# A change to a kernel

A Trainium2 kernel in Tile for eight cores. Each change is traced through the code before it is run; then its result is given, and at the end why.

## The inputs

From the reference program:

~~~python
kernel_name = 'mk_cond_seq_d2_seqx_r2_06de17'
~~~

The reference program's inputs, by name, type and shape, before any split over the cores:

~~~text
x: bfloat16 [8, 512, 512]
cond_2048: bfloat16 [8, 1024]
mask_BxSx1_fk1: bfloat16 [8, 512, 1]
L0_cond_ln_w: bfloat16 [512]
L0_cond_ln_b: bfloat16 [512]
L0_cond_Wq: bfloat16 [512, 512]
L0_cond_bq: bfloat16 [512]
L0_cond_Wk: bfloat16 [512, 512]
L0_cond_bk: bfloat16 [512]
L0_cond_Wv: bfloat16 [512, 512]
L0_cond_bv: bfloat16 [512]
L0_cond_W_emb: bfloat16 [1024, 1024]
L0_cond_b_emb: bfloat16 [1024]
L0_cond_ln2_w: bfloat16 [512]
L0_cond_ln2_b: bfloat16 [512]
L0_cond_W_out: bfloat16 [512, 512]
L0_cond_b_out: bfloat16 [512]
L1_cond_ln_g: bfloat16 [512]
L1_cond_ln_b: bfloat16 [512]
L1_cond_ada_w: bfloat16 [1536, 1024]
L1_cond_ada_b: bfloat16 [1536]
L1_cond_in_proj_w: bfloat16 [2048, 512]
L1_cond_conv_w: bfloat16 [1024, 4]
L1_cond_conv_b: bfloat16 [1024]
L1_cond_x_proj_w: bfloat16 [96, 1024]
L1_cond_dt_proj_w: bfloat16 [1024, 64]
L1_cond_dt_proj_b: bfloat16 [1024]
L1_cond_A_log: bfloat16 [1024, 16]
L1_cond_D_param: bfloat16 [1024]
L1_cond_out_proj_w: bfloat16 [512, 1024]
~~~

## The kernel

This version passes the check below.

~~~python
import concourse.bass as bass
import concourse.tile as tile
from concourse import mybir
from concourse.masks import make_identity
BF = mybir.dt.bfloat16
F32 = mybir.dt.float32
AF = mybir.ActivationFunctionType
ALU = mybir.AluOpType
AX = mybir.AxisListType
ET = mybir.EngineType
CORES = ("core_a", "core_b", "hbm")
EPS = 1e-5
N = 16
HALF = 256
NSPLIT = 3
NDA = 6
SET_EXP = "natural_log_exp_and_others"
def input_shard_spec():
    return {
        "x": (CORES, None, None),
        "cond_2048": (CORES, None),
        "mask_BxSx1_fk1": (CORES, None, None),
    }
def kernel(tc: tile.TileContext, ins: dict, outs: list) -> None:
    nc = tc.nc
    engines = {ET.Activation, ET.PE, ET.DVE, ET.Pool, ET.SP}
    with tc.sbuf_pool(name="keep", bufs=1) as keep, tc.tile_pool(name="dr", bufs=1, space=bass.MemoryType.DRAM) as dr:
        with tc.sbuf_pool(name="early", bufs=1) as early, tc.psum_pool(name="ps", bufs=8) as ps:
            with tc.manual_schedule(engines=engines):
                env = front(tc, nc, ins, keep, early, ps, dr)
        with (
            tc.sbuf_pool(name="late", bufs=1, reuse_waits="tile") as late,
            tc.psum_pool(name="ps2", bufs=1, reuse_waits="tile") as ps2,
        ):
            with tc.manual_schedule(engines=engines):
                back(tc, nc, outs[0], keep, late, ps2, dr, env)
class Env:
    pass
def front(tc, nc, ins, keep, early, ps, dr):
    V, S, G, PE, SY = nc.vector, nc.scalar, nc.gpsimd, nc.tensor, nc.sync
    def mm_tile(shape, dt=F32, name="mm"):
        return ps.tile(shape, dt, name=name, tag="mm", bufs=7)
    x_sb = early.tile([128, 4, 512], BF, name="x_sb")
    x_ap = ins["x"].rearrange("b (i p) d -> p (b i) d", p=128)
    for i in range(4):
        (SY if i % 2 == 0 else S).dma_start(out=x_sb[:, i, :], in_=x_ap[:, i, :])
    rows_a = early.tile([16, 128], BF, name="rows_a")
    def vec_rows(eng, dst, nm):
        eng.dma_start(out=dst, in_=ins[nm].rearrange("(r f) -> r f", f=128))
    def row(nm, name, eng, lo=0, hi=512):
        t = early.tile([1, hi - lo], BF, name=name)
        eng.dma_start(out=t[:], in_=ins[nm][lo:hi].rearrange("(o f) -> o f", o=1))
        return t
    def load_w(nm, eng, kt, f):
        t = early.tile([128, kt, f], BF, name="w_" + nm)
        eng.dma_start(out=t[:], in_=ins[nm].rearrange("(k p) f -> p k f", p=128))
        return t
    vec_rows(SY, rows_a[0:4, :], "L0_cond_ln_w")
    vec_rows(S, rows_a[4:8, :], "L0_cond_ln_b")
    S.preload_act_table_set(SET_EXP)
    SY.dma_start(out=rows_a[8:16, :], in_=ins["cond_2048"].rearrange("b (r f) -> (b r) f", f=128))
    wk = load_w("L0_cond_Wk", SY, 4, 512)
    kv_rows = early.tile([2, 512], BF, name="kv_rows")
    kb_rows = early.tile([2, 512], BF, name="kb_rows")
    warm = early.tile([128, 512], BF, name="warm")
    V.memset(warm[:], 0.0)
    V.memset(kv_rows[:], 1.0)
    V.memset(kb_rows[:], 1.0)
    mrow = early.tile([1, 512], BF, name="mrow")
    mcol_bf = early.tile([128, 4], BF, name="mcol_bf")
    G.dma_start(out=mrow[:], in_=ins["mask_BxSx1_fk1"].rearrange("b t o -> (b o) t"))
    G.dma_start(out=kb_rows[1:2, :], in_=ins["L0_cond_bk"].rearrange("(o f) -> o f", o=1))
    G.dma_start(out=mcol_bf[:], in_=ins["mask_BxSx1_fk1"].rearrange("b (i p) o -> p (b i o)", p=128))
    wv = load_w("L0_cond_Wv", SY, 4, 512)
    bvB = early.tile([128, 512], BF, name="bvB")
    SY.dma_start(out=bvB[:], in_=ins["L0_cond_bv"][0:512].partition_broadcast(128))
    wq = load_w("L0_cond_Wq", SY, 4, 512)
    convw = early.tile([128, 8, 4], BF, name="convw")
    SY.dma_start(out=convw[:], in_=ins["L1_cond_conv_w"].rearrange("(e p) j -> p e j", p=128))
    bq_row = row("L0_cond_bq", "bq_row", SY)
    row_specs = [("L0_cond_b_emb", 8), ("L0_cond_ln2_w", 4), ("L0_cond_ln2_b", 4), ("L1_cond_ln_g", 4),
                 ("L1_cond_ln_b", 4), ("L1_cond_ada_b", 12), ("L1_cond_conv_b", 8), ("L1_cond_D_param", 8)]
    nb = sum(r for _, r in row_specs)
    rows_b = early.tile([nb, 128], BF, name="rows_b")
    off_b, o = {}, 0
    for nm, r in row_specs:
        off_b[nm] = (o, o + r)
        o += r
    for nm, _ in row_specs:
        vec_rows(SY, rows_b[off_b[nm][0]:off_b[nm][1], :], nm)
    wemb = load_w("L0_cond_W_emb", SY, 8, 1024)
    bo_row = row("L0_cond_b_out", "bo_row", SY)
    wout0 = load_w("L0_cond_W_out", SY, 4, 512)
    alog = early.tile([128, 8, N], BF, name="alog")
    SY.dma_start(out=alog[:], in_=ins["L1_cond_A_log"].rearrange("(e p) n -> p e n", p=128))
    dtw_n = early.tile([128, 8, 64], BF, name="dtw_n")
    SY.dma_start(out=dtw_n[:], in_=ins["L1_cond_dt_proj_w"].rearrange("(e p) r -> p e r", p=128))
    dtwT = keep.tile([97, 1024], BF, name="dtwT")
    V.memset(dtwT[64:96, :], 0.0)
    SY.dma_start(out=dtwT[96:97, :], in_=ins["L1_cond_dt_proj_b"].rearrange("(o f) -> o f", o=1))
    gate_row = early.tile([1, 512], BF, name="gate_row")
    SY.dma_start(out=gate_row[:], in_=ins["L1_cond_ada_b"][1024:1536].rearrange("(o f) -> o f", o=1))
    adaT = early.tile([128, 8, 1024], BF, name="adaT")
    adaG = early.tile([128, 8, 512], BF, name="adaG")
    SY.dma_start_transpose(out=adaT[:], in_=ins["L1_cond_ada_w"][0:1024, :])
    SY.dma_start_transpose(out=adaG[:], in_=ins["L1_cond_ada_w"][1024:1536, :])
    winT = keep.tile([128, 4, 2048], BF, name="winT")
    SY.dma_start_transpose(out=winT[:, :, 0:1024], in_=ins["L1_cond_in_proj_w"][0:1024, :])
    xpT = keep.tile([128, 8, 96], BF, name="xpT")
    SY.dma_start_transpose(out=xpT[:], in_=ins["L1_cond_x_proj_w"][:, :])
    SY.dma_start_transpose(out=winT[:, :, 1024:2048], in_=ins["L1_cond_in_proj_w"][1024:2048, :])
    ident = keep.tile([128, 128], BF, name="ident")
    make_identity(nc, ident[:])
    nhalf = keep.tile([128, 4], F32, name="nhalf")
    V.memset(nhalf[:], -0.5)
    eps_c = keep.tile([128, 1], F32, name="eps_c")
    V.memset(eps_c[:], EPS)
    ones_row = early.tile([1, 128], BF, name="ones_row")
    V.memset(ones_row[:], 1.0)
    ind2 = early.tile([128, 2], BF, name="ind2")
    V.memset(ind2[:], 0.0)
    V.memset(ind2[0:64, 0:1], 1.0)
    V.memset(ind2[64:128, 1:2], 1.0)
    att_bd = early.tile([128, 4, 128], BF, name="att_bd")
    G.memset(att_bd[:], 0.0)
    mcol = early.tile([128, 4], F32, name="mcol")
    G.tensor_copy(out=mcol[:], in_=mcol_bf[:])
    G.tensor_scalar(out=kv_rows[0:1, :], in0=mrow[:], scalar1=-1.0, scalar2=1.0e6, op0=ALU.add, op1=ALU.mult)
    xin = keep.tile([128, 8, 515], BF, name="xin")
    G.memset(xin[:, :, 0:3], 0.0)
    xd = keep.tile([97, 512], BF, name="xd")
    G.memset(xd[96:97, :], 1.0)
    pw = ps.tile([128, 512], F32, name="pw", tag="pw", bufs=1)
    def fill(n):
        for _ in range(n):
            PE.matmul(pw[:, 0:448], lhsT=warm[:, 0:128], rhs=warm[:, 0:448], start=True, stop=True)
    fill(10)
    def stats(src, name):
        st = early.tile([128, 6], F32, name=name + "_st", tag="st", bufs=4)
        V.bn_stats(out=st[:], in_=src)
        mv = early.tile([128, 2], F32, name=name + "_mv", tag="mv", bufs=8)
        V.bn_aggr(out=mv[:], in_=st[:])
        return mv
    def rstd_act(mv, name):
        r = early.tile([128, 1], F32, name=name + "_r", tag="rstd", bufs=8)
        S.activation(out=r[:], in_=mv[:, 1:2], func=AF.Ln, bias=eps_c[:])
        S.activation(out=r[:], in_=r[:], func=AF.Exp, scale=-0.5)
        return r
    def rstd_pool(mv, name):
        r = early.tile([128, 1], F32, name=name + "_r", tag="rstd", bufs=8)
        V.tensor_scalar_add(out=mv[:, 1:2], in0=mv[:, 1:2], scalar1=EPS)
        G.tensor_tensor(out=r[:], in0=mv[:, 1:2], in1=nhalf[:, 0:1], op=ALU.pow)
        return r
    def hat(dst, src, mv, r):
        V.tensor_scalar(out=dst, in0=src, scalar1=mv[:, 0:1], scalar2=r[:], op0=ALU.subtract, op1=ALU.mult)
    xhat = early.tile([128, 4, 512], BF, name="xhat", tag="t2")
    xnT = early.tile([128, 4, 512], BF, name="xnT")
    pend = []
    for i in range(4):
        mv = stats(x_sb[:, i, :], f"ln1_{i}")
        pend.append((mv, rstd_act(mv, f"ln1_{i}")))
        if i >= 1:
            hat(xhat[:, i - 1, :], x_sb[:, i - 1, :], *pend[i - 1])
    hat(xhat[:, 3, :], x_sb[:, 3, :], *pend[3])
    pa = mm_tile([128, 16], BF, name="pa")
    PE.transpose(out=pa[:], in_=rows_a[:], identity=ident[0:16, 0:16])
    cols_a = keep.tile([128, 16], F32, name="cols_a")
    S.copy(out=cols_a[:], in_=pa[:])
    pts = [mm_tile([128, 512], BF, name="pt") for k in range(4)]
    for i in range(4):
        for k in range(4):
            PE.transpose(out=pts[k][:, i * 128:(i + 1) * 128], in_=xhat[:, i, k * 128:(k + 1) * 128], identity=ident[:])
        fill(3 if i < 3 else 4)
    for k in range(4):
        if k % 2 == 0:
            S.activation(out=xnT[:, k, :], in_=pts[k][:], func=AF.Identity, scale=cols_a[:, k:k + 1], bias=cols_a[:, 4 + k:5 + k])
        else:
            V.tensor_scalar(out=xnT[:, k, :], in0=pts[k][:], scalar1=cols_a[:, k:k + 1], scalar2=cols_a[:, 4 + k:5 + k],
                            op0=ALU.mult, op1=ALU.add)
    cnd = cols_a[:, 8:16]
    sg = keep.tile([128, 8], F32, name="sg")
    S.activation(out=sg[:], in_=cnd, func=AF.Exp, scale=-1.0)
    V.tensor_scalar_add(out=sg[:], in0=sg[:], scalar1=1.0)
    V.reciprocal(out=sg[:], in_=sg[:])
    sc_bf = keep.tile([128, 8], BF, name="sc_bf")
    V.tensor_tensor(out=sc_bf[:], in0=cnd, in1=sg[:], op=ALU.mult)
    dw = keep.tile([128, 8, 4, 128], BF, name="dw")
    dD = keep.tile([128, 8, 128], BF, name="dD")
    def conv_diag(e):
        G.tensor_tensor(out=dw[:, e], in0=ident[:].unsqueeze(1).to_broadcast([128, 4, 128]),
                        in1=convw[:, e, :].unsqueeze(2).to_broadcast([128, 4, 128]), op=ALU.mult)
    ek = early.tile([128, 4, 512], BF, name="ek", tag="t1")
    ksum = keep.tile([128, 4], F32, name="ksum")
    for j in range(4):
        pk = mm_tile([128, 512], name="pk")
        for k in range(4):
            PE.matmul(pk[:], lhsT=wk[:, k, j * 128:(j + 1) * 128], rhs=xnT[:, k, :], start=(k == 0), stop=False)
        PE.matmul(pk[:], lhsT=kb_rows[:, j * 128:(j + 1) * 128], rhs=kv_rows[:], start=False, stop=True)
        nm = early.tile([128, 1], F32, name="nm", tag="nm", bufs=4)
        V.tensor_reduce(out=nm[:], in_=pk[:], axis=AX.X, op=ALU.max, negate=True)
        S.activation(out=ek[:, j, :], in_=pk[:], func=AF.Exp, bias=nm[:], accum_out=ksum[:, j:j + 1])
    sc_rep = early.tile([128, 8, 128], BF, name="sc_rep")
    v_sb = early.tile([128, 4, 512], BF, name="v_sb")
    def values(i):
        pv = mm_tile([128, 512], name="pv")
        for k in range(4):
            PE.matmul(pv[:], lhsT=xnT[:, k, i * 128:(i + 1) * 128], rhs=wv[:, k, :], start=(k == 0), stop=(k == 3))
        V.tensor_tensor(out=v_sb[:, i, :], in0=pv[:], in1=bvB[:], op=ALU.add)
    ekT = early.tile([128, 4, 512], BF, name="ekT")
    def keys_t(i):
        pt = mm_tile([128, 512], BF, name="pt")
        for j in range(4):
            PE.transpose(out=pt[:, j * 128:(j + 1) * 128], in_=ek[:, j, i * 128:(i + 1) * 128], identity=ident[:])
        S.activation(out=ekT[:, i, :], in_=pt[:], func=AF.Copy, scale=mcol[:, i:i + 1])
    eq = early.tile([128, 4, 512], BF, name="eq", tag="t3")
    eqT = early.tile([128, 4, 512], BF, name="eqT")
    def queries(i):
        pq = mm_tile([128, 512], name="pq")
        for k in range(4):
            PE.matmul(pq[:], lhsT=xnT[:, k, i * 128:(i + 1) * 128], rhs=wq[:, k, :], start=(k == 0), stop=False)
        PE.matmul(pq[:], lhsT=ones_row[:], rhs=bq_row[:], start=False, stop=True)
        qm = early.tile([128, 8], F32, name="qm", tag="qm", bufs=2)
        pq3 = pq[:].rearrange("p (h d) -> p h d", d=64)
        V.tensor_reduce(out=qm[:], in_=pq3, axis=AX.X, op=ALU.max)
        qs = early.tile([128, 8, 64], F32, name="qs", tag="f32tmp", bufs=4)
        V.tensor_tensor(out=qs[:], in0=pq3, in1=qm[:].unsqueeze(2).to_broadcast([128, 8, 64]), op=ALU.subtract)
        S.activation(out=eq[:, i, :], in_=qs[:].rearrange("p h d -> p (h d)"), func=AF.Exp)
    def normalize(i):
        qsum = early.tile([128, 8], F32, name="qsum", tag="qsum", bufs=2)
        eq3 = eq[:, i, :].rearrange("p (h d) -> p h d", d=64)
        V.tensor_reduce(out=qsum[:], in_=eq3, axis=AX.X, op=ALU.add)
        V.reciprocal(out=qsum[:], in_=qsum[:])
        G.tensor_tensor(out=eq3, in0=eq3, in1=qsum[:].unsqueeze(2).to_broadcast([128, 8, 64]), op=ALU.mult)
    def queries_t(i):
        pt = mm_tile([128, 512], BF, name="pt")
        for j in range(4):
            PE.transpose(out=pt[:, j * 128:(j + 1) * 128], in_=eq[:, i, j * 128:(j + 1) * 128], identity=ident[:])
        S.copy(out=eqT[:, :, i * 128:(i + 1) * 128], in_=pt[:].rearrange("p (j t) -> p j t", j=4))
    for e in range(6):
        conv_diag(e)
    values(0)
    queries(0)
    for i in range(4):
        keys_t(i)
    values(1)
    queries(1)
    normalize(0)
    G.tensor_copy(out=sc_rep[:], in_=sc_bf[:].unsqueeze(2).to_broadcast([128, 8, 128]))
    conv_diag(6)
    values(2)
    queries(2)
    normalize(1)
    conv_diag(7)
    values(3)
    queries_t(0)
    queries(3)
    queries_t(1)
    normalize(2)
    rk = keep.tile([128, 4], F32, name="rk")
    V.reciprocal(out=rk[:], in_=ksum[:])
    patt = mm_tile([128, 4, 128], name="patt")
    for j in range(4):
        for i in range(4):
            PE.matmul(patt[:, j, :], lhsT=ekT[:, i, j * 128:(j + 1) * 128], rhs=v_sb[:, i, j * 128:(j + 1) * 128],
                      start=(i == 0), stop=(i == 3))
    for lo in (0, 64):
        V.tensor_tensor(out=att_bd[lo:lo + 64, :, lo:lo + 64], in0=patt[lo:lo + 64, :, lo:lo + 64],
                        in1=rk[lo:lo + 64, :].unsqueeze(2).to_broadcast([64, 4, 64]), op=ALU.mult)
    normalize(3)
    pb = mm_tile([128, nb], BF, name="pb")
    PE.transpose(out=pb[:], in_=rows_b[:], identity=ident[0:nb, 0:nb])
    cols_b = keep.tile([128, nb], F32, name="cols_b")
    S.copy(out=cols_b[:], in_=pb[:])
    def colb(nm, a=0, b=None):
        lo, hi = off_b[nm]
        return cols_b[:, lo + a:(hi if b is None else lo + b)]
    def g_add1(ap):
        G.tensor_scalar(out=ap, in0=ap, scalar1=1.0, scalar2=1.0, op0=ALU.add, op1=ALU.mult)
    pe_ = pw[:, 448:456]
    for m in range(8):
        for k in range(8):
            PE.matmul(pe_[:, m:m + 1], lhsT=wemb[:, k, m * 128:(m + 1) * 128], rhs=sc_bf[:, k:k + 1],
                      start=(k == 0), stop=(k == 7))
    emb = keep.tile([128, 8], F32, name="emb")
    s2 = keep.tile([128, 4], F32, name="s2")
    b2 = keep.tile([128, 4], F32, name="b2")
    V.tensor_tensor(out=emb[:], in0=pe_, in1=colb("L0_cond_b_emb"), op=ALU.add)
    g_add1(emb[:, 0:4])
    G.tensor_tensor(out=s2[:], in0=emb[:, 0:4], in1=colb("L0_cond_ln2_w"), op=ALU.mult)
    G.tensor_tensor(out=b2[:], in0=emb[:, 0:4], in1=colb("L0_cond_ln2_b"), op=ALU.mult)
    G.tensor_tensor(out=b2[:], in0=b2[:], in1=emb[:, 4:8], op=ALU.add)
    yhat = early.tile([128, 4, 512], BF, name="yhat", tag="t2")
    yns = {}
    def attend(i, rstd):
        py = mm_tile([128, 512], name="py")
        for j in range(4):
            PE.matmul(py[:, j * 128:(j + 1) * 128], lhsT=eqT[:, j, i * 128:(i + 1) * 128], rhs=att_bd[:, j, :],
                      start=True, stop=True)
        mv = stats(py[:], f"ln2_{i}")
        yns[i] = (py[:], mv, rstd(mv, f"ln2_{i}"))
    Aneg = keep.tile([128, 8, N], F32, name="Aneg")
    S.activation(out=Aneg[:], in_=alog[:], func=AF.Exp)
    G.tensor_tensor(out=dD[:], in0=ident[:].unsqueeze(1).to_broadcast([128, 8, 128]),
                    in1=colb("L1_cond_D_param").unsqueeze(2).to_broadcast([128, 8, 128]), op=ALU.mult)
    queries_t(2)
    attend(0, rstd_act)
    attend(1, rstd_act)
    fill(2)
    queries_t(3)
    S.preload_act_table_set("silu_and_others")
    hat(yhat[:, 0, :], *yns[0])
    hat(yhat[:, 1, :], *yns[1])
    attend(2, rstd_pool)
    fill(3)
    attend(3, rstd_pool)
    hat(yhat[:, 2, :], *yns[2])
    hat(yhat[:, 3, :], *yns[3])
    x1 = keep.tile([128, 4, 512], F32, name="x1")
    x1h = early.tile([128, 4, 512], BF, name="x1h", tag="t1")
    hT = early.tile([128, 4, 512], BF, name="hT", tag="t3")
    xn3T = keep.tile([128, 4, 512], BF, name="xn3T")
    pos, x1s = {}, {}
    def resid_start(i):
        pos[i] = mm_tile([128, 512], name="po")
        PE.matmul(pos[i][:], lhsT=ident[:], rhs=x_sb[:, i, :], start=True, stop=False)
        PE.matmul(pos[i][:], lhsT=ones_row[:], rhs=bo_row[:], start=False, stop=False)
    def hidden(hf):
        pt = mm_tile([128, 4, HALF], BF, name="pt")
        for k in range(4):
            for q in range(2):
                i = 2 * hf + q
                PE.transpose(out=pt[:, k, q * 128:(q + 1) * 128], in_=yhat[:, i, k * 128:(k + 1) * 128], identity=ident[:])
        for k in range(4):
            S.activation(out=hT[:, k, hf * HALF:(hf + 1) * HALF], in_=pt[:, k, :], func=AF.Silu,
                         scale=s2[:, k:k + 1], bias=b2[:, k:k + 1])
    def resid(i):
        po = pos[i]
        for k in range(4):
            PE.matmul(po[:], lhsT=hT[:, k, i * 128:(i + 1) * 128], rhs=wout0[:, k, :], start=False, stop=(k == 3))
        mv = stats(po[:], f"ln3_{i}")
        x1s[i] = (mv, rstd_pool(mv, f"ln3_{i}"))
    def x1hat(i):
        mv, r = x1s[i]
        if i % 2 == 0:
            hat(x1h[:, i, :], pos[i][:], mv, r)
        else:
            nmr = early.tile([128, 1], F32, name="nmr", tag="nmr", bufs=2)
            G.tensor_scalar(out=nmr[:], in0=mv[:, 0:1], scalar1=r[:], scalar2=-1.0, op0=ALU.mult, op1=ALU.mult)
            S.activation(out=x1h[:, i, :], in_=pos[i][:], func=AF.Identity, scale=r[:], bias=nmr[:])
    def keep_x1(i):
        S.copy(out=x1[:, i, :], in_=pos[i][:])
    s3 = keep.tile([128, 4], F32, name="s3")
    b3 = keep.tile([128, 4], F32, name="b3")
    def modulate(hf):
        pt = mm_tile([128, 4, HALF], BF, name="pt")
        for k in range(4):
            for q in range(2):
                i = 2 * hf + q
                PE.transpose(out=pt[:, k, q * 128:(q + 1) * 128], in_=x1h[:, i, k * 128:(k + 1) * 128], identity=ident[:])
        return pt
    def modulate_evac(hf, pt, both):
        tsl = slice(hf * HALF, (hf + 1) * HALF)
        for k in range(4):
            if both and k % 2 == 0:
                S.activation(out=xn3T[:, k, tsl], in_=pt[:, k, :], func=AF.Identity, scale=s3[:, k:k + 1], bias=b3[:, k:k + 1])
            else:
                V.tensor_scalar(out=xn3T[:, k, tsl], in0=pt[:, k, :], scalar1=s3[:, k:k + 1], scalar2=b3[:, k:k + 1],
                                op0=ALU.mult, op1=ALU.add)
    gate = keep.tile([128, 512], BF, name="gate")
    pg = pos["g"] = mm_tile([128, 512], name="pg")
    def gate_part(lo, hi):
        for k in range(lo, hi):
            PE.matmul(pg[:], lhsT=sc_rep[:, k, :], rhs=adaG[:, k, :], start=(k == 0), stop=False)
        if hi == 8:
            PE.matmul(pg[:], lhsT=ones_row[:], rhs=gate_row[:], start=False, stop=True)
    hidden(0)
    resid_start(0)
    resid_start(1)
    pad = pw[:, 456:464]
    for m in range(8):
        for k in range(8):
            PE.matmul(pad[:, m:m + 1], lhsT=adaT[:, k, m * 128:(m + 1) * 128], rhs=sc_bf[:, k:k + 1],
                      start=(k == 0), stop=(k == 7))
    hidden(1)
    resid(0)
    resid(1)
    resid_start(2)
    resid_start(3)
    ada = keep.tile([128, 8], F32, name="ada")
    V.tensor_tensor(out=ada[:], in0=pad, in1=colb("L1_cond_ada_b", 0, 8), op=ALU.add)
    g_add1(ada[:, 4:8])
    G.tensor_tensor(out=s3[:], in0=ada[:, 4:8], in1=colb("L1_cond_ln_g"), op=ALU.mult)
    G.tensor_tensor(out=b3[:], in0=ada[:, 4:8], in1=colb("L1_cond_ln_b"), op=ALU.mult)
    G.tensor_tensor(out=b3[:], in0=b3[:], in1=ada[:, 0:4], op=ALU.add)
    x1hat(0)
    x1hat(1)
    resid(2)
    resid(3)
    gate_part(0, 8)
    u = keep.tile([128, 8, 512], BF, name="u")
    sz = keep.tile([128, 8, 512], BF, name="sz")
    B_t = keep.tile([128, 4, N], BF, name="B_t")
    def in_proj(alloc, e2, hf, eng):
        t0 = hf * HALF
        pi = alloc([128, 2, HALF], name="pi")
        for q in range(2):
            e = 2 * e2 + q
            for k in range(4):
                PE.matmul(pi[:, q, :], lhsT=winT[:, k, e * 128:(e + 1) * 128], rhs=xn3T[:, k, t0:t0 + HALF],
                          start=(k == 0), stop=(k == 3))
        dst = xin[:, 2 * e2:2 * e2 + 2, 3 + t0:3 + t0 + HALF]
        if eng is V:
            return [("V", lambda: V.tensor_copy(out=dst, in_=pi[:]))]
        return [("S", lambda: S.copy(out=dst, in_=pi[:]))]
    def conv(alloc, e2, hf, func):
        t0 = hf * HALF
        pc = alloc([128, 2, HALF], name="pc")
        for q in range(2):
            e = 2 * e2 + q
            for j in range(4):
                PE.matmul(pc[:, q, :], lhsT=dw[:, e, j, :], rhs=xin[:, e, t0 + j:t0 + j + HALF],
                          start=(j == 0), stop=(j == 3))
        return [("S", lambda e=2 * e2 + q, q=q: S.activation(
            out=u[:, e, t0:t0 + HALF], in_=pc[:, q, :], func=func, bias=colb("L1_cond_conv_b", e, e + 1))) for q in range(2)]
    def z_proj(alloc, e2, hf, func):
        t0 = hf * HALF
        pz = alloc([128, 2, HALF], name="pz")
        for q in range(2):
            e = 2 * e2 + q
            for k in range(4):
                PE.matmul(pz[:, q, :], lhsT=winT[:, k, 1024 + e * 128:1024 + (e + 1) * 128], rhs=xn3T[:, k, t0:t0 + HALF],
                          start=(k == 0), stop=(k == 3))
        return [("S", lambda: S.activation(out=sz[:, 2 * e2:2 * e2 + 2, t0:t0 + HALF], in_=pz[:], func=func))]
    def x_proj(alloc, hf):
        t0 = hf * HALF
        px = alloc([96, HALF], name="px")
        for e in range(8):
            PE.matmul(px[:], lhsT=xpT[:, e, :], rhs=u[:, e, t0:t0 + HALF], start=(e == 0), stop=(e == 7))
        return [("V", lambda: V.tensor_copy(out=xd[0:96, t0:t0 + HALF], in_=px[:]))]
    def b_cols(alloc, hf):
        pB = alloc([128, 2, 32], BF, name="pB")
        for q in range(2):
            tb = 2 * hf + q
            PE.transpose(out=pB[:, q, :], in_=xd[64:96, tb * 128:(tb + 1) * 128], identity=ident[64:96, 64:96])
        return [("V", lambda: V.tensor_copy(out=B_t[:, 2 * hf:2 * hf + 2, :], in_=pB[:, :, 0:16]))]
    def run(fs):
        for _, f in fs:
            f()
    pm = modulate(0)
    modulate_evac(0, pm, True)
    x1hat(2)
    run(in_proj(mm_tile, 0, 0, V))
    run(in_proj(mm_tile, 1, 0, S))
    x1hat(3)
    G.tensor_scalar(out=Aneg[:], in0=Aneg[:], scalar1=-1.0, scalar2=1.0, op0=ALU.mult, op1=ALU.mult)
    run(conv(mm_tile, 0, 0, AF.Silu))
    keep_x1(0)
    V.tensor_copy(out=gate[:], in_=pg[:])
    run(in_proj(mm_tile, 2, 0, V))
    run(conv(mm_tile, 1, 0, AF.Silu))
    keep_x1(1)
    run(in_proj(mm_tile, 3, 0, V))
    run(conv(mm_tile, 2, 0, AF.Silu))
    run(conv(mm_tile, 3, 0, AF.Silu))
    pdw = mm_tile([64, 1024], BF, name="pdw")
    for e in range(8):
        PE.transpose(out=pdw[:, e * 128:(e + 1) * 128], in_=dtw_n[:, e, :], identity=ident[:])
    V.tensor_copy(out=dtwT[0:64, :], in_=pdw[:])
    keep_x1(2)
    keep_x1(3)
    run(z_proj(mm_tile, 0, 0, AF.Silu))
    run(z_proj(mm_tile, 1, 0, AF.Silu))
    run(x_proj(mm_tile, 0))
    dt_sb = keep.tile([128, 8, 512], F32, name="dt_sb")
    def dt_proj(alloc, e2, hf):
        t0 = hf * HALF
        pd = alloc([128, 2, HALF], name="pd")
        for q in range(2):
            e = 2 * e2 + q
            PE.matmul(pd[:, q, :], lhsT=dtwT[:, e * 128:(e + 1) * 128], rhs=xd[:, t0:t0 + HALF], start=True, stop=True)
        return [("S", lambda: S.activation(out=dt_sb[:, 2 * e2:2 * e2 + 2, t0:t0 + HALF], in_=pd[:], func=AF.Softplus))]
    env = Env()
    env.__dict__.update({k: v for k, v in locals().items() if k != "env"})
    env.cscr = [dr.tile([N, HALF], BF, name=f"cscr{hf}") for hf in range(2)]
    SY.dma_start(out=env.cscr[0][:], in_=xd[80:96, 0:HALF])
    run(b_cols(mm_tile, 0))
    pm = modulate(1)
    S.preload_act_table_set("softplus")
    for e2 in range(4):
        run(dt_proj(mm_tile, e2, 0))
    S.preload_act_table_set(SET_EXP)
    modulate_evac(1, pm, False)
    return env
def back(tc, nc, out, keep, late, ps, dr, env):
    V, S, G, PE, SY = nc.vector, nc.scalar, nc.gpsimd, nc.tensor, nc.sync
    ident, xd, B_t, Aneg, dt_sb, u, sz, dD, gate, x1 = (
        getattr(env, k) for k in ("ident", "xd", "B_t", "Aneg", "dt_sb", "u", "sz", "dD", "gate", "x1"))
    def mm_tile(shape, dt=F32, name="mm"):
        return ps.tile(shape, dt, name=name, tag="mm", bufs=3)
    dB = late.tile([128, 4, N, 128], BF, name="dB")
    Cb = late.tile([128, N, 512], BF, name="Cb")
    dA_bufs = [late.tile([128, 1024], F32, name=f"dA{r}") for r in range(NDA)]
    yz = late.tile([128, 8, 512], BF, name="yz")
    hl = late.tile([128, 8, N], BF, name="hl")
    cw = late.tile([128, 8, N], BF, name="cw")
    ex0 = late.tile([128, 8, N], F32, name="ex0")
    mine = late.tile([128, 4, 512], BF, name="mine")
    every = [late.tile([128, 8, 512], BF, name=f"every{g}")[:] for g in range(2)]
    every.insert(0, env.winT[:].rearrange("p k f -> p (k f)").rearrange("p (r f) -> p r f", r=8))
    E0 = 8 - NSPLIT
    woT = late.tile([128, 8, 512], BF, name="woT")
    for b in dA_bufs:
        G.memset(b[:].rearrange("p (n t) -> p n t", t=HALF)[:, :, 0:1], 0.0)
    def load_c(hf):
        t0 = hf * HALF
        for h in range(2):
            SY.dma_start(out=Cb[:, 8 * h:8 * h + 8, t0:t0 + HALF], in_=env.cscr[hf][8 * h:8 * h + 8, :].partition_broadcast(128))
    def diag_b(eng, tb, g):
        eng.tensor_tensor(out=dB[:, tb, 4 * g:4 * g + 4, :], in0=ident[:].unsqueeze(1).to_broadcast([128, 4, 128]),
                          in1=B_t[:, tb, 4 * g:4 * g + 4].unsqueeze(2).to_broadcast([128, 4, 128]), op=ALU.mult)
    dtuT = {}
    dtus = {}
    def make_dtu(eng, gi):
        e, t0, tl = groups[gi]
        dtu = late.tile([128, HALF], BF, name="dtu", tag="dtu", bufs=3)
        eng.tensor_tensor(out=dtu[:, 0:tl], in0=dt_sb[:, e, t0:t0 + tl], in1=u[:, e, t0:t0 + tl], op=ALU.mult)
        dtus[gi] = dtu
    def prep(gi, eng):
        e, t0, tl = groups[gi]
        dtu = dtus.pop(gi)
        ptu = mm_tile([128, HALF], BF, name="ptu")
        for q in range(tl // 128):
            PE.transpose(out=ptu[:, q * 128:(q + 1) * 128], in_=dtu[:, q * 128:(q + 1) * 128], identity=ident[:])
        t = late.tile([128, 2, 128], BF, name="dtuT", tag="dtuT", bufs=3)
        dst, src = t[:, 0:tl // 128, :], ptu[:, 0:tl].rearrange("p (a b) -> p a b", b=128)
        if eng is V:
            V.tensor_copy(out=dst, in_=src)
        else:
            S.copy(out=dst, in_=src)
        dtuT[e, t0] = t
    def carry(lo, hi):
        G.tensor_tensor(out=cw[:, lo:hi, :], in0=ex0[:, lo:hi, :], in1=hl[:, lo:hi, :], op=ALU.mult)
    def start_decay(t0):
        V.tensor_tensor(out=ex0[:], in0=Aneg[:], in1=dt_sb[:, :, t0:t0 + 1].to_broadcast([128, 8, N]), op=ALU.mult)
        S.activation(out=ex0[:], in_=ex0[:], func=AF.Exp)
    groups = [(e, 0, HALF) for e in range(8)]
    groups += [(e, HALF, HALF if e < E0 else 128) for e in range(8)]
    groups += [(e, HALF + 128, 128) for e in range(E0, 8)]
    pieces, first_piece, last_piece = [], {}, {}
    for gi, (e, t0, tl) in enumerate(groups):
        nn = 1024 // tl
        first_piece[gi] = len(pieces)
        for n0 in range(0, N, nn):
            pieces.append((gi, e, t0, tl, n0, nn))
        last_piece[gi] = len(pieces) - 1
    K = len(pieces)
    k_b = first_piece[8]
    first_small = first_piece[8 + E0]
    pbbs, hcs, pys, hs = {}, {}, {}, {}
    def exps(k):
        gi, e, t0, tl, n0, nn = pieces[k]
        da = dA_bufs[k % NDA][:].rearrange("p (n t) -> p n t", t=tl)
        if first_small <= k < first_small + NDA:
            G.memset(da[:, :, 0:1], 0.0)
        for q in range(nn):
            S.activation(out=da[:, q, 1:tl], in_=dt_sb[:, e, t0 + 1:t0 + tl], func=AF.Exp, scale=Aneg[:, e, n0 + q:n0 + q + 1])
    def bmm(k):
        gi, e, t0, tl, n0, nn = pieces[k]
        pbb = ps.tile([128, 1024], F32, name="pbb", tag="big", bufs=2)
        pbbs[k] = pbb
        pb3 = pbb[:].rearrange("p (n t) -> p n t", t=tl)
        carry = t0 > 0
        nq = nn // 2
        tb0 = t0 // 128
        for g in range(2):
            ns = slice(g * nq, (g + 1) * nq)
            for b in reversed(range(tl // 128)):
                PE.matmul(pb3[:, ns, b * 128:(b + 1) * 128], lhsT=dtuT[e, t0][:, b, :],
                          rhs=dB[:, tb0 + b, n0 + g * nq:n0 + (g + 1) * nq, :], start=True, stop=not (carry and b == 0))
            if carry:
                PE.matmul(pb3[:, ns, 0], lhsT=ident[:], rhs=cw[:, e, n0 + g * nq:n0 + (g + 1) * nq], start=False, stop=True)
    def scan(k):
        gi, e, t0, tl, n0, nn = pieces[k]
        h = late.tile([128, 1024], BF, name="h", tag="h", bufs=6)
        V.tensor_tensor_scan(out=h[:], data0=dA_bufs[k % NDA][:], data1=pbbs.pop(k)[:], initial=0.0, op0=ALU.mult, op1=ALU.add)
        h3 = h[:].rearrange("p (n t) -> p n t", t=tl)
        hc = late.tile([128, 1024], BF, name="hc", tag="hc", bufs=4)
        hcs[k] = hc[:].rearrange("p (n t) -> p n t", t=tl)
        G.tensor_tensor(out=hcs[k], in0=h3, in1=Cb[:, n0:n0 + nn, t0:t0 + tl], op=ALU.mult)
        hs[k] = h3
    def save_state(k):
        gi, e, t0, tl, n0, nn = pieces[k]
        h3 = hs.pop(k)
        if t0 + tl < 512:
            S.copy(out=hl[:, e, n0:n0 + nn], in_=h3[:, :, tl - 1])
    def ysum(k):
        gi, e, t0, tl, n0, nn = pieces[k]
        if k == first_piece[gi]:
            pys[gi] = ps.tile([128, HALF], F32, name="py", tag="py", bufs=1)
            PE.matmul(pys[gi][:, 0:tl], lhsT=dD[:, e, :], rhs=u[:, e, t0:t0 + tl], start=True, stop=False)
        py = pys[gi][:, 0:tl]
        hc = hcs.pop(k)
        for q in range(nn):
            PE.matmul(py, lhsT=ident[:], rhs=hc[:, q, :], start=False, stop=(k == last_piece[gi] and q == nn - 1))
    def gated(gi):
        e, t0, tl = groups[gi]
        V.tensor_tensor(out=yz[:, e, t0:t0 + tl], in0=pys[gi][:, 0:tl], in1=sz[:, e, t0:t0 + tl], op=ALU.mult)
    def project(i):
        po = mm_tile([128, 512], name="po2")
        for e in range(8):
            PE.matmul(po[:], lhsT=yz[:, e, i * 128:(i + 1) * 128], rhs=woT[:, e, :], start=(e == 0), stop=(e == 7))
        V.tensor_tensor(out=mine[:, i, :], in0=po[:], in1=x1[:, i, :], op=ALU.add)
    def gather(g, lo, nt):
        with tc.collective(replica_groups=[list(range(8))], shared_outs=[every[g]], sems=1) as cc:
            (recv,) = cc.sems
            cc.remote_dma_broadcast_einops(every[g], mine[:, lo:lo + nt, :].rearrange("p i d -> p (i d)"),
                                           remote_sem=recv, repeat="R p f -> S p R f")
            cc.wait_inc(recv, 16, acquire=[every[g]])
        for r in range(8):
            SY.dma_start(out=out[r, lo * 128:(lo + nt) * 128, :].rearrange("(i p) d -> p i d", p=128),
                         in_=every[g][:, r, :].rearrange("p (i d) -> p i d", d=512))
    def act_silu(parts, first=True, last=None):
        def f():
            if first:
                S.preload_act_table_set("silu_and_others")
            for ap in parts:
                S.activation(out=ap, in_=ap, func=AF.Silu)
            if last:
                S.preload_act_table_set(last)
        return f
    def dt_all():
        return [x for e2 in range(4) for x in env.dt_proj(mm_tile, e2, 1)] + [("S", lambda: S.preload_act_table_set(SET_EXP))]
    def x_rest():
        SY.dma_start(out=env.cscr[1][:], in_=xd[80:96, HALF:512])
        load_c(1)
        return env.b_cols(mm_tile, 1)
    pe_work, act_work = {}, {}
    seq = [lambda: env.in_proj(mm_tile, 0, 1, V), lambda: env.in_proj(mm_tile, 1, 1, V),
           lambda: env.in_proj(mm_tile, 2, 1, V), lambda: env.conv(mm_tile, 0, 1, AF.Identity),
           lambda: env.in_proj(mm_tile, 3, 1, V), lambda: env.conv(mm_tile, 1, 1, AF.Identity),
           lambda: env.conv(mm_tile, 2, 1, AF.Identity), lambda: env.conv(mm_tile, 3, 1, AF.Identity),
           lambda: env.z_proj(mm_tile, 2, 0, AF.Copy), lambda: env.z_proj(mm_tile, 3, 0, AF.Copy)]
    for i, f in enumerate(seq):
        pe_work[i] = f
    KS = len(seq) + 1
    act_work[KS] = [act_silu([u[:, :, HALF:512], sz[:, 4:8, 0:HALF]], last="softplus")]
    pe_work[KS + 2] = lambda: env.x_proj(mm_tile, 1)
    pe_work[KS + 4] = lambda: dt_all() + x_rest()
    for i in range(4):
        pe_work[KS + 6 + i] = lambda i=i: env.z_proj(mm_tile, i, 1, AF.Copy)
    act_work[k_b] = [act_silu([sz[:, :, HALF:512]], last=SET_EXP)]
    dve_work, pool_work = {}, {}
    for g in range(4):
        for q in range(2):
            (pool_work if q else dve_work).setdefault(KS + 7 + 2 * g, []).append(
                lambda g=g, q=q: diag_b(G if q else V, 2 + q, g))
    dve_work.setdefault(KS + 14, []).append(lambda: V.tensor_tensor(
        out=woT[:], in0=woT[:], in1=gate[:].unsqueeze(1).to_broadcast([128, 8, 512]), op=ALU.mult))
    act_work.setdefault(KS + 7, []).append(lambda: start_decay(HALF))
    pool_work.setdefault(k_b - 4, []).append(lambda: carry(0, 6))
    pool_work.setdefault(k_b + 6, []).append(lambda: carry(6, 8))
    act_work.setdefault(last_piece[15] - 3, []).append(lambda: start_decay(HALF + 128))
    for e in range(E0, 8):
        pool_work.setdefault(last_piece[e + 8] + 2, []).append(lambda e=e: carry(e, e + 1))
    due = {last_piece[gi] + 2: gi for gi in range(len(groups))}
    after = {}
    after[last_piece[7] + 4] = [lambda: project(0)]
    after[last_piece[7] + 5] = [lambda: project(1)]
    after[last_piece[7] + 7] = [lambda: gather(0, 0, 2)]
    after[last_piece[15] + 3] = [lambda: project(2), lambda: gather(1, 2, 1)]
    load_c(0)
    SY.dma_start_transpose(out=woT[:], in_=env.ins["L1_cond_out_proj_w"][:, :])
    for g in range(2):
        for tb in range(2):
            diag_b(V, tb, g)
    make_dtu(V, 0)
    for g in range(2, 4):
        for tb in range(2):
            diag_b(G, tb, g)
    prep(0, V)
    AH = NDA - 1
    for k in range(AH):
        exps(k)
    bmm(0)
    evac_act, evac = [], []
    for k in range(K + 3):
        for gi in range(1, len(groups)):
            if max(0, first_piece[gi] - 7) == k:
                make_dtu(G, gi)
            if max(0, first_piece[gi] - 3) == k:
                prep(gi, S)
        if k + 1 < K:
            bmm(k + 1)
        if 0 <= k - 2 < K:
            ysum(k - 2)
        if k + AH < K:
            exps(k + AH)
        if 0 <= k - 1 < K:
            save_state(k - 1)
        for f in evac_act:
            f()
        old, evac = evac, (pe_work[k]() if k in pe_work else [])
        evac_act = [f for eng, f in evac if eng == "S"]
        for f in act_work.get(k, []) + pool_work.get(k, []):
            f()
        if k < K:
            scan(k)
        for eng, f in old:
            if eng == "V":
                f()
        for f in dve_work.get(k, []):
            f()
        if k in due:
            gated(due[k])
        for f in after.get(k, []):
            f()
    project(3)
    gather(2, 3, 1)
~~~

## The check

Each version is built for the chip and then run in the instruction-level simulator with its race detector on. The run must end, and the outputs must be finite and agree with the reference within bounds. A version can fail by a data race, a semaphore race, a deadlock, NaN or inf, wrong values, a read of memory that it has not written, or a refusal by the build. The simulator fills memory that was never written with NaN and refuses most reads of bytes that still belong to an earlier tile. Tile gives a tile its slot at its first write; tiles of one tag take their slots in the order in which the code first writes them, while other ready work may be reordered; a deadlock over slots is found when the kernel is built.

## Change 1, to the kernel above

~~~diff
--- before.py
+++ after.py
@@ -302,19 +302,18 @@
     S.activation(out=Aneg[:], in_=alog[:], func=AF.Exp)
     G.tensor_tensor(out=dD[:], in0=ident[:].unsqueeze(1).to_broadcast([128, 8, 128]),
                     in1=colb("L1_cond_D_param").unsqueeze(2).to_broadcast([128, 8, 128]), op=ALU.mult)
-    queries_t(2)
     attend(0, rstd_act)
     attend(1, rstd_act)
-    fill(2)
-    queries_t(3)
     S.preload_act_table_set("silu_and_others")
     hat(yhat[:, 0, :], *yns[0])
     hat(yhat[:, 1, :], *yns[1])
-    attend(2, rstd_pool)
-    fill(3)
-    attend(3, rstd_pool)
-    hat(yhat[:, 2, :], *yns[2])
-    hat(yhat[:, 3, :], *yns[3])
+    pad = pw[:, 456:464]
+    for m in range(8):
+        for k in range(8):
+            PE.matmul(pad[:, m:m + 1], lhsT=adaT[:, k, m * 128:(m + 1) * 128], rhs=sc_bf[:, k:k + 1],
+                      start=(k == 0), stop=(k == 7))
+    queries_t(2)
+    fill(2)
     x1 = keep.tile([128, 4, 512], F32, name="x1")
     x1h = early.tile([128, 4, 512], BF, name="x1h", tag="t1")
     hT = early.tile([128, 4, 512], BF, name="hT", tag="t3")
@@ -367,36 +366,36 @@
                 V.tensor_scalar(out=xn3T[:, k, tsl], in0=pt[:, k, :], scalar1=s3[:, k:k + 1], scalar2=b3[:, k:k + 1],
                                 op0=ALU.mult, op1=ALU.add)
     gate = keep.tile([128, 512], BF, name="gate")
-    pg = pos["g"] = mm_tile([128, 512], name="pg")
-    def gate_part(lo, hi):
-        for k in range(lo, hi):
+    def make_gate():
+        pg = mm_tile([128, 512], name="pg")
+        for k in range(8):
             PE.matmul(pg[:], lhsT=sc_rep[:, k, :], rhs=adaG[:, k, :], start=(k == 0), stop=False)
-        if hi == 8:
-            PE.matmul(pg[:], lhsT=ones_row[:], rhs=gate_row[:], start=False, stop=True)
+        PE.matmul(pg[:], lhsT=ones_row[:], rhs=gate_row[:], start=False, stop=True)
+        V.tensor_copy(out=gate[:], in_=pg[:])
     hidden(0)
-    resid_start(0)
-    resid_start(1)
-    pad = pw[:, 456:464]
-    for m in range(8):
-        for k in range(8):
-            PE.matmul(pad[:, m:m + 1], lhsT=adaT[:, k, m * 128:(m + 1) * 128], rhs=sc_bf[:, k:k + 1],
-                      start=(k == 0), stop=(k == 7))
-    hidden(1)
-    resid(0)
-    resid(1)
-    resid_start(2)
-    resid_start(3)
+    queries_t(3)
+    attend(2, rstd_pool)
+    attend(3, rstd_pool)
+    hat(yhat[:, 2, :], *yns[2])
+    hat(yhat[:, 3, :], *yns[3])
     ada = keep.tile([128, 8], F32, name="ada")
     V.tensor_tensor(out=ada[:], in0=pad, in1=colb("L1_cond_ada_b", 0, 8), op=ALU.add)
     g_add1(ada[:, 4:8])
     G.tensor_tensor(out=s3[:], in0=ada[:, 4:8], in1=colb("L1_cond_ln_g"), op=ALU.mult)
     G.tensor_tensor(out=b3[:], in0=ada[:, 4:8], in1=colb("L1_cond_ln_b"), op=ALU.mult)
     G.tensor_tensor(out=b3[:], in0=b3[:], in1=ada[:, 0:4], op=ALU.add)
+    resid_start(0)
+    resid_start(1)
+    resid(0)
+    resid(1)
+    hidden(1)
+    resid_start(2)
+    resid_start(3)
     x1hat(0)
     x1hat(1)
+    pm = modulate(0)
     resid(2)
     resid(3)
-    gate_part(0, 8)
     u = keep.tile([128, 8, 512], BF, name="u")
     sz = keep.tile([128, 8, 512], BF, name="sz")
     B_t = keep.tile([128, 4, N], BF, name="B_t")
@@ -446,7 +445,6 @@
     def run(fs):
         for _, f in fs:
             f()
-    pm = modulate(0)
     modulate_evac(0, pm, True)
     x1hat(2)
     run(in_proj(mm_tile, 0, 0, V))
@@ -455,7 +453,6 @@
     G.tensor_scalar(out=Aneg[:], in0=Aneg[:], scalar1=-1.0, scalar2=1.0, op0=ALU.mult, op1=ALU.mult)
     run(conv(mm_tile, 0, 0, AF.Silu))
     keep_x1(0)
-    V.tensor_copy(out=gate[:], in_=pg[:])
     run(in_proj(mm_tile, 2, 0, V))
     run(conv(mm_tile, 1, 0, AF.Silu))
     keep_x1(1)
@@ -469,7 +466,6 @@
     keep_x1(2)
     keep_x1(3)
     run(z_proj(mm_tile, 0, 0, AF.Silu))
-    run(z_proj(mm_tile, 1, 0, AF.Silu))
     run(x_proj(mm_tile, 0))
     dt_sb = keep.tile([128, 8, 512], F32, name="dt_sb")
     def dt_proj(alloc, e2, hf):
@@ -490,6 +486,7 @@
         run(dt_proj(mm_tile, e2, 0))
     S.preload_act_table_set(SET_EXP)
     modulate_evac(1, pm, False)
+    make_gate()
     return env
 def back(tc, nc, out, keep, late, ps, dr, env):
     V, S, G, PE, SY = nc.vector, nc.scalar, nc.gpsimd, nc.tensor, nc.sync
@@ -522,7 +519,7 @@
     dtus = {}
     def make_dtu(eng, gi):
         e, t0, tl = groups[gi]
-        dtu = late.tile([128, HALF], BF, name="dtu", tag="dtu", bufs=3)
+        dtu = late.tile([128, HALF], BF, name="dtu", tag="dtu", bufs=4)
         eng.tensor_tensor(out=dtu[:, 0:tl], in0=dt_sb[:, e, t0:t0 + tl], in1=u[:, e, t0:t0 + tl], op=ALU.mult)
         dtus[gi] = dtu
     def prep(gi, eng):
@@ -531,7 +528,7 @@
         ptu = mm_tile([128, HALF], BF, name="ptu")
         for q in range(tl // 128):
             PE.transpose(out=ptu[:, q * 128:(q + 1) * 128], in_=dtu[:, q * 128:(q + 1) * 128], identity=ident[:])
-        t = late.tile([128, 2, 128], BF, name="dtuT", tag="dtuT", bufs=3)
+        t = late.tile([128, 2, 128], BF, name="dtuT", tag="dtuT", bufs=4)
         dst, src = t[:, 0:tl // 128, :], ptu[:, 0:tl].rearrange("p (a b) -> p a b", b=128)
         if eng is V:
             V.tensor_copy(out=dst, in_=src)
@@ -557,6 +554,8 @@
     k_b = first_piece[8]
     first_small = first_piece[8 + E0]
     pbbs, hcs, pys, hs = {}, {}, {}, {}
+    def prep_at(gi):
+        return first_piece[gi] - 6
     def exps(k):
         gi, e, t0, tl, n0, nn = pieces[k]
         da = dA_bufs[k % NDA][:].rearrange("p (n t) -> p n t", t=tl)
@@ -628,8 +627,10 @@
             if last:
                 S.preload_act_table_set(last)
         return f
-    def dt_all():
-        return [x for e2 in range(4) for x in env.dt_proj(mm_tile, e2, 1)] + [("S", lambda: S.preload_act_table_set(SET_EXP))]
+    def dt_a():
+        return [("S", lambda: S.preload_act_table_set("softplus"))] + [x for e2 in range(3) for x in env.dt_proj(mm_tile, e2, 1)]
+    def dt_b():
+        return [("A", f) for _, f in env.dt_proj(mm_tile, 3, 1)] + [("A", lambda: S.preload_act_table_set(SET_EXP))]
     def x_rest():
         SY.dma_start(out=env.cscr[1][:], in_=xd[80:96, HALF:512])
         load_c(1)
@@ -639,24 +640,26 @@
            lambda: env.in_proj(mm_tile, 2, 1, V), lambda: env.conv(mm_tile, 0, 1, AF.Identity),
            lambda: env.in_proj(mm_tile, 3, 1, V), lambda: env.conv(mm_tile, 1, 1, AF.Identity),
            lambda: env.conv(mm_tile, 2, 1, AF.Identity), lambda: env.conv(mm_tile, 3, 1, AF.Identity),
+           lambda: env.z_proj(mm_tile, 1, 0, AF.Copy),
            lambda: env.z_proj(mm_tile, 2, 0, AF.Copy), lambda: env.z_proj(mm_tile, 3, 0, AF.Copy)]
     for i, f in enumerate(seq):
         pe_work[i] = f
     KS = len(seq) + 1
-    act_work[KS] = [act_silu([u[:, :, HALF:512], sz[:, 4:8, 0:HALF]], last="softplus")]
-    pe_work[KS + 2] = lambda: env.x_proj(mm_tile, 1)
-    pe_work[KS + 4] = lambda: dt_all() + x_rest()
+    act_work[KS] = [act_silu([sz[:, 2:8, 0:HALF], u[:, :, HALF:512]], last=SET_EXP)]
+    pe_work[KS + 3] = lambda: env.x_proj(mm_tile, 1)
+    pe_work[KS + 5] = dt_a
+    pe_work[KS + 6] = lambda: dt_b() + x_rest()
     for i in range(4):
-        pe_work[KS + 6 + i] = lambda i=i: env.z_proj(mm_tile, i, 1, AF.Copy)
+        pe_work[KS + 8 + i] = lambda i=i: env.z_proj(mm_tile, i, 1, AF.Copy)
     act_work[k_b] = [act_silu([sz[:, :, HALF:512]], last=SET_EXP)]
     dve_work, pool_work = {}, {}
     for g in range(4):
         for q in range(2):
-            (pool_work if q else dve_work).setdefault(KS + 7 + 2 * g, []).append(
+            (pool_work if q else dve_work).setdefault(KS + 9 + 2 * g, []).append(
                 lambda g=g, q=q: diag_b(G if q else V, 2 + q, g))
-    dve_work.setdefault(KS + 14, []).append(lambda: V.tensor_tensor(
+    dve_work.setdefault(KS + 16, []).append(lambda: V.tensor_tensor(
         out=woT[:], in0=woT[:], in1=gate[:].unsqueeze(1).to_broadcast([128, 8, 512]), op=ALU.mult))
-    act_work.setdefault(KS + 7, []).append(lambda: start_decay(HALF))
+    act_work.setdefault(KS + 9, []).append(lambda: start_decay(HALF))
     pool_work.setdefault(k_b - 4, []).append(lambda: carry(0, 6))
     pool_work.setdefault(k_b + 6, []).append(lambda: carry(6, 8))
     act_work.setdefault(last_piece[15] - 3, []).append(lambda: start_decay(HALF + 128))
@@ -685,9 +688,9 @@
     evac_act, evac = [], []
     for k in range(K + 3):
         for gi in range(1, len(groups)):
-            if max(0, first_piece[gi] - 7) == k:
+            if max(0, first_piece[gi] - 10) == k:
                 make_dtu(G, gi)
-            if max(0, first_piece[gi] - 3) == k:
+            if max(0, prep_at(gi)) == k:
                 prep(gi, S)
         if k + 1 < K:
             bmm(k + 1)
@@ -701,6 +704,9 @@
             f()
         old, evac = evac, (pe_work[k]() if k in pe_work else [])
         evac_act = [f for eng, f in evac if eng == "S"]
+        for eng, f in evac:
+            if eng == "A":
+                f()
         for f in act_work.get(k, []) + pool_work.get(k, []):
             f()
         if k < K:
~~~

### Trace

1. Hunks in order.
 - Front, attention tail: `queries_t(2)`, `queries_t(3)` and `attend(2)`/`attend(3)` move later. The `pad` matmuls (`pw[:, 456:464]`) move earlier.
 - Front, gate: `pg` becomes a local of `make_gate`, called last. `hidden(0)` now stands before `queries_t(3)`. `resid(0)`/`resid(1)` precede `hidden(1)`. `modulate(0)` precedes `resid(2)`. Tags touched: `mm` (7 banks), `t3`.
 - `z_proj(1, 0)` leaves the front and joins `seq` in the back.
 - `dtu` and `dtuT`: 3 bufs to 4.
 - `prep_at` puts the prep at `first_piece - 6` (was -3); `make_dtu` moves to -10 (was -7).
 - `dt_all` splits into `dt_a` (preload plus three tiles) and `dt_b` (the fourth tile, evacuated in the same trip under "A").
 - `seq` has 11 entries, KS moves from 11 to 12, and the offsets of later work shift. `act_silu` covers `sz[:, 2:8, 0:HALF]`.
 - The loop runs the "A" items at once.

2. Front, `mm` slots. New order of first writes: py0, py1, pt(q2), pt(h0), pt(q3), py2, py3, po0, po1, pt(h1), po2, po3, pm, pi0, pi1, pc0. Could po0 to po3, which live until `keep_x1`, exhaust seven banks? When pi0 is written, the live tiles are po0 to po3 and pm, five plus pi0. The old order also held `pg`. The count goes down, so there is always a free bank.

3. Front, tag `t3`. `hT` shares one slot with `eq`. `hidden(0)` writes `hT` on S, but `queries_t(3)`, which reads `eq[:, 3, ...]`, now comes after it. Is this a cycle? The S activation waits for the PE transposes of `queries_t(3)`. Those follow only the PE transposes of `hidden(0)`, need `normalize(3)` from G, and take a free `mm` bank. Nothing on PE up to there waits for the `hT` write: `attend(2)` uses the `eqT` copy of `queries_t(2)`, earlier on S. `attend(3)` waits for the S copy that follows `hT`, which is itself behind `queries_t(3)` on PE. The order is acyclic.

4. `pad` and `fill` share the bank of `pw`. `fill(2)` after `pad` has `start=True`. The Trainium skill states, on PSUM, that `first_mm` clears bits and not data, so columns 456 to 463 stay until `ada` reads them. All matmuls of `pad` are finished groups by then. The V reads of `pe_` and `pad` are ordered against PE by Tile.

5. The gate. `gate` is written by `V.tensor_copy` inside `make_gate` and first read at KS + 16 = 28 in the back. `sc_rep`, `adaG`, `ones_row` and `gate_row` are in `early`, still open. Written before read.

6. `sz[:, 2:4, 0:HALF]`. `z_proj(1, 0)` is `seq[8]`, so it is issued at k = 8 and evacuated at k = 9; z2 and z3 at k = 10 and 11. The Silu runs at k = 12. The first reader of `sz[:, 2]` is `gated(2)` at `last_piece[2] + 2 = 13`. In time.

7. Pieces. Groups 0 to 7 have four pieces (firsts 0, 4, ..., 28), groups 8 to 12 have firsts 32 to 48, and the small ones have 52, 54, 56, 58, 60, 62. K = 64.
 - `dtuT` at k = 50: prep(15) is new, while 14, 13 and 12 still live (12 has piece 51 in `bmm(51)` later in that trip). That is four of four.
 - k = 52: groups 16, 15, 14, 13: four. k = 18: groups 6, 5, 4: three. It fits.
 - `dtu` lives four trips, so at most two or three tiles. It fits.

8. Data for group 8: `make_dtu(8)` at 32 - 10 = 22 reads `dt_sb[:, 0, 256:512]`. `dt_a` issues at 17 and its evacuations stand at 18; `dt_b` is at 18. Written earlier in the code than read.

9. Now the back's `mm` tag: `bufs=3`, unchanged, with `big` taking four banks and `py` one. Which tiles overlap around `dt_a`? KS = 12, so `x_proj` is at 15 and its V evacuation at 16. `dt_a` is at 17. The prep before that is `prep(5)` at 20 - 6 = 14, long copied. At k = 17, `dt_proj` writes pd0, pd1 and pd2, and all three banks are full. Their Softplus closures go into `evac_act` and run in trip 18.

10. Trip 18 in code order. `prep_at(6) = 24 - 6 = 18`, so the head of the trip calls `prep(6, S)`:
 - PE: `PE.transpose(out=ptu[...], ...)`, the first write of a fourth `mm` tile.
 - S: `S.copy(out=dst, in_=src)`, reading `ptu`.
 Then come `bmm(19)`, `ysum(16)`, `exps(23)`, `save_state(17)`, and only then `for f in evac_act: f()`, with the softplus preload and the three Softplus activations on S that free pd0, pd1 and pd2.

11. Question: can `ptu` get a bank? It needs one of pd0 to pd2 released. Each is read only by its Softplus on S. On S the copy of `ptu` stands before them, and that copy waits for the PE transpose. So PE waits for S's Softplus, the Softplus is behind S's copy, and the copy waits for PE. The Trainium skill states, for ScalarE, a strict FIFO queue, and `tc.manual_schedule(engines=engines)` lists Activation and PE, so the written order of each engine appears to be kept. The cycle does not depend on timing.

12. Does the old code contradict this, having written four pd tiles in one trip with three banks? There KS = 11, so `dt_all` was at 15 and the evacuations at 16. The old preps fell at 13 and 17 (`first_piece - 3`), none at 16. In trip 16, S had only `exps(21)` and `save_state(15)` ahead of the Softplus, needing `scan(15)` and its `bmm(15)`, issued on PE in trip 14. So pd3 merely waited on PE while S went on. In the new code the prep's S copy lands exactly in the evacuation trip, which makes the difference.

13. Other trips: with preps at 2, 6, 10 and 14, at most one or two `mm` tiles await evacuation when `ptu` is written, so three banks suffice. At 22 (`prep(7)`) one z tile is pending. These go through; trip 18 alone closes the cycle.

14. Weighing. The front reorderings, the bank contents, and the `dtu`/`dtuT` counts hold. The one fault is the slot cycle at k = 18 between `ptu` of group 6 and pd0 to pd2. It holds on every schedule that keeps the written order of S and PE, and would be found as the build assigns slots. Only a freedom to move the S copy behind the Softplus would escape it. The forecast is a deadlock.

Verdict before the run: it deadlocks (chance of passing: 9 in 100).

### Result

The version deadlocked.

~~~text
concourse.bass_interp.DeadlockException: Deadlock detected!
Tile ptu_1560 (needed by I-1561, InstMatmult from kernel.py::530) is waiting for a slot of tag 'mm' of pool 'ps2' (bufs=3); all of that tag's slots are held by pd_1546, pd_1549, pd_1552.
If the tiles on a line above must be live at the same time, raise bufs= for their tag or give some of them another tag.
Core 0, ins I-1562, InstMatmult from kernel.py::530 deadlocked waiting for instruction I-1561, InstMatmult from kernel.py::530 to start in instruction I-1562
Core 0, ins I-1564, InstTensorCopy from kernel.py::536 deadlocked waiting for instruction I-1561, InstMatmult from kernel.py::530 to complete in instruction I-1564
Core 0, ins I-1564, InstTensorCopy from kernel.py::536 deadlocked waiting for instruction I-1562, InstMatmult from kernel.py::530 to complete in instruction I-1564
Core 0, ins I-1568, InstMatmult from kernel.py::577 deadlocked waiting for instruction I-1562, InstMatmult from kernel.py::530 to start in instruction I-1568
Core 0, ins I-1569, InstMatmult from kernel.py::577 deadlocked waiting for instruction I-1568, InstMatmult from kernel.py::577 to start in instruction I-1569
Core 0, ins I-1570, InstMatmult from kernel.py::577 deadlocked waiting for instruction I-1568, InstMatmult from kernel.py::577 to start in instruction I-1570
Core 0, ins I-1571, InstMatmult from kernel.py::577 deadlocked waiting for instruction I-1569, InstMatmult from /opt
~~~

## Trying a fix

Steps 10 and 11 found it: `ptu_1560` is `prep(6, S)` at trip 18, and `pd_1546`, `pd_1549`, `pd_1552` are `dt_a`'s three tiles. That `ptu` must precede `dt_a`; a fourth bank is unavailable, since `mm`, `big` and `py` already fill eight.

~~~diff
--- before.py
+++ after.py
@@ -556,5 +556,5 @@
     pbbs, hcs, pys, hs = {}, {}, {}, {}
     def prep_at(gi):
-        return first_piece[gi] - 6
+        return first_piece[gi] - (7 if gi == 6 else 6)
     def exps(k):
         gi, e, t0, tl, n0, nn = pieces[k]
~~~

`prep(6)` moves to trip 17, before `dt_a`, so its S copy needs no Softplus; pd2 at worst waits for that copy. Px is evacuated in trip 16. `make_dtu(6)` stands at 14, and `dtuT` holds groups 4, 5 and 6, three of four. In trip 18 pd3 and pB wait only for Softplus work already ahead on S. The remaining risk is a later fault that the deadlock hid; the recounted back trips show none. Chance of passing: 88 in 100.

The patched version passed the check.

The run confirms that the patched version builds and passes in the simulator; it was not run on a chip. The patch cures the fault by making `ptu` of group 6 precede the pd tiles. It puts that prep one trip earlier than the change did, so that group's `dtuT` tile is held one trip longer. "Must precede `dt_a`" is too strong: issuing the `evac_act` closures before the preps of a trip would also break the cycle. The front's reordered hunks were not tested alone.

## Why change 1 failed

Under `manual_schedule` each listed engine keeps its written order, so a copy that waits for a tile's first write may not stand, on the evacuating engine, ahead of the reads that free its slot. The build's message bears this out. Before the change the spacing protected these lines: no prep fell in the trip that evacuated `dt_all`, so S reached its Softplus activations without a copy that waited for PE work written behind the pd tiles.

On a chip. The build stops while the instructions are being ordered, so no program exists and nothing reaches a chip.

The trace in hindsight. The forecast was right. Steps 9 to 11 decided it, and the message shows the same holders and the same waiting tile.

Step 11 rested on a guess, "the written order of each engine appears to be kept", since the lines of the scheduler are not printed; the result bears it out for this copy.

The failing run does not settle the front reorderings or the `dtu` and `dtuT` counts. The patched version keeps the front reorderings and both buffer counts, moves only the prep of group 6, and passes, so together they are sound in the simulator. The trace named no second fault, and the patched version showed none.

To carry over. When a change moves a periodic producer such as `prep` under a manual schedule, list for each trip the tiles of its tag still awaiting evacuation, and check that no copy of the new tile stands, on the evacuating engine, ahead of the reads that free its slot.
